# A change to a kernel

A Trainium2 kernel in raw Bass. Each change is traced through the code before it is run; then its result is given, and at the end why.

## The inputs

From the reference program:

~~~python
kernel_name = 'mk_gps_d1_gnn_r32_2ffeb4'
~~~

The reference program's inputs, by name, type and shape:

~~~text
x: float32 [512, 1024]
src: int32 [8192]
dst: int32 [8192]
L0_gnn_W_hh: float32 [2048, 1024]
L0_gnn_b_hh: float32 [1024]
L0_gnn_W_oo: float32 [2048, 1024]
L0_gnn_b_oo: float32 [1024]
L0_gnn_W_ho: float32 [2048, 1024]
L0_gnn_b_ho: float32 [1024]
L0_gnn_W_a: float32 [1024, 1]
L0_gnn_b_a: float32 [1]
L0_gnn_W_hn: float32 [2048, 1024]
L0_gnn_b_hn: float32 [1024]
L0_gnn_W_on: float32 [2048, 1024]
L0_gnn_b_on: float32 [1024]
L0_mix_w_qkv: float32 [1024, 3072]
L0_mix_b_qkv: float32 [3072]
L0_mix_w_proj: float32 [1024, 1024]
L0_mix_b_proj: float32 [1024]
L0_ffn_ln1_g: float32 [1024]
L0_ffn_ln1_b: float32 [1024]
L0_ffn_w1: float32 [128, 1024]
L0_ffn_b1: float32 [128]
L0_ffn_ln2_g: float32 [128]
L0_ffn_ln2_b: float32 [128]
L0_ffn_w2: float32 [1024, 128]
L0_ffn_b2: float32 [1024]
~~~

## The kernel

This version passes the check below. Parts that the changes do not touch are left out, as marked.

~~~python
import numpy as np
import concourse.bass as bass
from concourse import mybir
F32 = mybir.dt.float32
F32R = mybir.dt.float32r
BF16 = mybir.dt.bfloat16
FP16 = mybir.dt.float16
I32 = mybir.dt.int32
U32 = mybir.dt.uint32
ALU = mybir.AluOpType
ACT = mybir.ActivationFunctionType
AX = mybir.AxisListType
RMAX = bass.bass_isa.ReduceOp.max
RADD = bass.bass_isa.ReduceOp.add
P = 128
N = 512
D = 1024
H = 128
HEADS = 16
HD = D // HEADS
MT = N // P
KT = D // P
CW = 512
HALF = KT * CW // 2
E = 8192
ET = E // P
E_HH, E_OO = 256, 1280
T_HO = (E - E_HH - E_OO) // P
T_OO = E_OO // P
LN_EPS = 1e-5
ROUND = 12582912.0
NEG = -3.0e38
TABLES = 8
(HN0, HN1, HHT0, HHB0, HHT1, HHB1, K0, V0, K1, V1, Q0, Q1, ON0, ON1, PR0, PR1,
 BHN0, BHN1, BON0, BON1) = range(TABLES, TABLES + 20)
CHUNKS = TABLES + 20
BIASED = [c for c in range(TABLES) if c % 4 < 2] + [HN0, HN1, HHT0, HHT1, K0, V0, K1, V1, ON0, ON1, PR0, PR1]
STORED = list(range(TABLES)) + [HN0, HN1, ON0, ON1, PR0, PR1]
HH = (HHT0, HHB0, HHT1, HHB1)
ROWS = {c: list(range(MT)) for c in range(CHUNKS)}
ROWS.update({c: [0] for c in (HN0, HN1, BHN0, BHN1)})
ROWS.update({c: [1, 2, 3] for c in (ON0, ON1, BON0, BON1)})
ROWS.update({c: [0, 1] for c in HH})
FIRST = {}
_n = 0
for _c in range(CHUNKS):
    FIRST[_c] = _n
    _n += len(ROWS[_c])
T_GATHERED = T_HO + T_OO
PAIRS = {4: 2, 5: 2, 6: 2, 7: 2, HN0: 0, HN1: 1, HHT0: 1, HHB0: 1, HHT1: 1, HHB1: 1, K0: 2, V0: 3, K1: 2, V1: 3,
         Q0: 2, Q1: 2, ON0: 2, ON1: 2, PR0: 0}
assert sum(PAIRS.values()) * 2 <= T_GATHERED
PAIRS[PR0] = T_GATHERED // 2 - sum(PAIRS.values())
SLOTS = 6
HEAD = 4
POWERS = [(0, "r1"), (0, "r2"), (1, "r1"), (1, "r2"), (0, "r3"), (2, "r1"), (2, "r2"), (1, "r3"),
          (3, "r1"), (3, "r2"), (2, "r3"), (3, "r3")]
USES = [("k", a, j) for a in range(2) for j in range(4)] + [("q", 0, j) for j in range(4)] + \
       [("q", 1, 0), ("q", 1, 1), ("q", 1, 2), ("z", 0, 0), ("z", 0, 1), ("q", 1, 3), ("z", 0, 2), ("z", 0, 3)] + \
       [("z", 1, j) for j in range(4)]
ATTEND = {(Q1, 2): [(0, 0), (0, 1)], (Q1, 3): [(0, 2), (0, 3)], (ON0, 2): [(1, 0), (1, 1)], (ON1, 0): [(1, 2), (1, 3)]}
DEN8 = {(Q1, 0): 0, (ON0, 0): 1}
def build(nc, x, src, dst, wt, bias_rows, bq, w_a, b_a, ln1_g, ln1_b, w1, b1, ln2_g, ln2_b, w2, b2, out):
    xn_d = nc.dram_tensor("xn_scratch", (MT, P, D), F32, kind="Internal").ap()
    table_d = nc.dram_tensor("edge_tables", (2 * 2 * N, D), F32, kind="Internal").ap()
    table_tiles = table_d.rearrange("(b m p) d -> b m p d", m=MT, p=P)
    top_d = nc.dram_tensor("node_top", (MT, P, D), F32, kind="Internal").ap()
    mix_d = nc.dram_tensor("mix_out", (MT, P, D), F32, kind="Internal").ap()
    place = [16512]
    def region(nbytes):
        at = place[0]
        place[0] += (nbytes + 31) // 32 * 32
        assert place[0] <= 229344, place[0]
        return at
    def sb(name, shape, dt, at=None):
        size = int(np.prod(shape[1:])) * mybir.dt.size(dt)
        return nc.alloc_sbuf_tensor_at(name, shape, dt, offset=region(size) if at is None else at)
# ... lines 78 to 98 left out
    other = sb("other_node", [P, 2, N], BF16, at_edge + 4096)
# ... lines 100 to 141 left out
    m_bc = sb("max_bc", [P, N], F32, at_run + 2048)
    den_tmp = sb("den_tmp", [P, N], F32, at_run)
    rden = sb("rden", [P, N], F32, at_run + 2048)
    iota = sb("iota", [P, N], FP16)
# ... lines 146 to 160 left out
    dst_f = sb("dst_f", [P, ET], F32)
# ... lines 162 to 166 left out
    mx_e = sb("max_of_edge", [P, ET], F32)
# ... lines 168 to 185 left out
    bank = [nc.alloc_psum_tensor(f"bank{i}", [P, CW], F32) for i in range(8)]
    def sem(name):
        return nc.alloc_semaphore(name)
# ... lines 189 to 192 left out
    bias_loaded = sem("bias_loaded")
# ... lines 194 to 202 left out
    xT_lo_done = sem("xT_lo_done")
    w_hi_done = sem("w_hi_done")
    w_lo_done = sem("w_lo_done")
    bias_hi_done = sem("bias_hi_done")
    bias_lo_done = sem("bias_lo_done")
    prod_ready = sem("prod_ready")
    evac_done = sem("evac_done")
# ... lines 210 to 239 left out
    max_done = sem("max_done")
    mx_gathered = sem("mx_gathered")
# ... lines 242 to 280 left out
    xT, feat_src, feat_dst = ([[t[:, k, :] for k in range(KT)] for t in pair]
                              for pair in ((xT_hi, xT_lo), (feat_src_hi, feat_src_lo), (feat_dst_hi, feat_dst_lo)))
    oT = [[t[:, :] for t in half] for half in (oT_hi, oT_lo)]
    ZT = [hot_z[:, k % 2, :] for k in range(KT)]
    def f32(ap):
        return ap.bitcast(F32)
    def use_of(kind, a, j):
        return USES.index((kind, a, j))
    def bias_no(c):
        return sum(b < c for b in BIASED)
    def evac_no(c, i):
        return FIRST[c] + i + 1 - sum(len(ROWS[b]) for b in HH if b < c)
# ... lines 293 to 305 left out
    def stored_no(c):
        return sum(len(ROWS[b]) for b in STORED if b < c)
# ... lines 308 to 310 left out
    def _(sp):
        for m in range(MT):
            sp.dma_start(x_in[:, m, :], x[m]).then_inc(x_loaded[m], 16)
        def load_half(c, h):
            sp.dma_start(raw[:, h, :], wt[c, :, h * HALF:(h + 1) * HALF]).then_inc(raw_loaded[h], 16)
        def load_bias(b):
            for row in (0, 32):
                sp.dma_start(b_raw[row:row + 1, :], bias_rows[b]).then_inc(bias_loaded, 16)
        def store(n_tile, slot, dram):
            sp.wait_ge(evac_done, n_tile + HEAD)
            sp.dma_start(dram, stage[:, slot, :]).then_inc(stage_stored[slot], 16)
        load_half(0, 0)
        load_half(0, 1)
        sp.wait_ge(dve_consts, 1)
        load_bias(0)
        sp.dma_start(w1_raw[:, :], w1).then_inc(w12_loaded, 16)
        sp.dma_start(w2_raw[:, :, :], w2).then_inc(w12_loaded, 16)
        for h in range(2):
            sp.wait_ge(w_lo_done, h + 1)
            load_half(1, h)
        sp.wait_ge(bias_lo_done, 1)
        load_bias(1)
        for m in range(MT):
            sp.wait_ge(xn_ready, m + 1)
            sp.dma_start(xn_d[m], xn[:, m, :]).then_inc(xn_stored, 16)
        with sp.Fori(0, TABLES // 4) as i:
            for cc in range(4):
                c = i * 4 + cc
                for h in range(2):
                    sp.wait_ge(w_lo_done, i * 8 + (2 * (cc + 1) + h + 1))
                    load_half(c + 2, h)
                if cc >= 2:
                    sp.wait_ge(bias_lo_done, i * 2 + cc)
                    load_bias(i * 2 + cc)
                for m in range(MT):
                    store(i * 16 + (4 * cc + m + 1), m % 2,
                          table_tiles[i * 2 + cc // 2, m, :, (cc % 2) * CW:(cc % 2 + 1) * CW])
        for c in range(TABLES, PR1 + 1):
            if c + 2 <= BHN1:
                if c + 2 == BHN1:
                    break
                for h in range(2):
                    sp.wait_ge(w_lo_done, 2 * (c + 1) + h + 1)
                    load_half(c + 2, h)
                if c + 2 in BIASED:
                    sp.wait_ge(bias_lo_done, bias_no(c + 2))
                    load_bias(bias_no(c + 2))
            if c in STORED:
                dram = mix_d if c in (PR0, PR1) else top_d
                col = 0 if c in (HN0, ON0, PR0) else CW
                for i, m in enumerate(ROWS[c]):
                    s = (stored_no(c) + i) % 2
                    store(evac_no(c, i), s, dram[m, :, col:col + CW])
        for i, m in enumerate(ROWS[PR1]):
            store(evac_no(PR1, i), (stored_no(PR1) + i) % 2, mix_d[m, :, CW:D])
        sp.wait_ge(prod_ready, FIRST[BHN0] + HEAD)
        sp.wait_ge(xn_stored, 16 * MT)
        for m in range(MT):
            sp.dma_start(xn_raw[:, m, :], xn_d[m]).then_inc(xnr_loaded, 16)
        for c in (BHN1, BON0):
            for h in range(2):
                sp.wait_ge(w_lo_done, 2 * (c - 1) + h + 1)
                load_half(c, h)
        for s in range(2):
            sp.wait_ge(stage_stored[s], 16 * (stored_no(PR1 + 1) // 2))
        sp.wait_ge(xn_lo_done, MT)
        for m in range(MT):
# ... lines 378 to 388 left out
        for h in range(2):
            sp.wait_ge(w_lo_done, 2 * BON0 + h + 1)
            load_half(BON1, h)
        for m in range(MT):
# ... lines 393 to 396 left out
    def _(pool):
# ... lines 398 to 427 left out
        for s in range(2):
            pool.wait_ge(stage_stored[s], 16 * (4 * MT // 2))
        def gather(s, index, rows, landed, op=ALU.bypass):
            pool.indirect_dma_start(
                rows_sum[:, s, :], None, table_d[0:rows, :],
                bass.IndirectOffsetOnAxis(ap=index.bitcast(U32), axis=0), compute_op=op,
            ).then_inc(landed[s], 16)
        HB = SLOTS // 2
        with pool.Fori(0, T_HO // SLOTS) as i:
            for b in range(2):
                pool.wait_ge(edge_dot, i * SLOTS + (HB * (b + 1) - SLOTS + 8))
                pool.sem_inc(pool_turn, 1)
                pool.tensor_copy(idx_now[:, b, 0, :], src_row[:, bass.ds(i * SLOTS + HB * b, HB)]).then_inc(idx_copied, 1)
                pool.tensor_copy(idx_now[:, b, 1, :], dst_row[:, bass.ds(i * SLOTS + HB * b, HB)]).then_inc(idx_copied, 1)
                pool.wait_ge(idx_copied, i * 4 + 2 * (b + 1))
                pool.sem_inc(pool_turn, 1)
# ... lines 444 to 454 left out
        first = T_HO // SLOTS * SLOTS
        for t in range(first, T_GATHERED + 1):
            if t == T_HO:
                for s in range(2):
                    pool.wait_ge(stage_stored[s], 16 * (TABLES * MT // 2))
            if t < T_GATHERED:
                pool.wait_ge(edge_dot, t + 1 - SLOTS + 8)
                gather(t % SLOTS, src_row[:, t:t + 1], 2 * N if t < T_HO else 4 * N, src_landed)
            if t > first:
                pool.wait_ge(src_landed[(t - 1) % SLOTS], 16 * ((t - 1) // SLOTS + 1))
                gather((t - 1) % SLOTS, dst_row[:, t - 1:t], 2 * N if t - 1 < T_HO else 4 * N, dst_added, ALU.add)
        pool.wait_ge(edge_max, ET)
        pool.partition_all_reduce(m_bc[:, :], run[:, :], P, RMAX).then_inc(max_done, 1)
        for m in range(MT):
            pool.wait_ge(xn_hi_done, m + 1)
# ... lines 470 to 473 left out
        def power(n):
            pool.wait_ge(rstd_asked, n + MT + 1)
            m, which = POWERS[n]
            src_c, dst_c = {"r1": (0, 1), "r2": (2, 3), "r3": (8, 9)}[which]
            pool.tensor_tensor(sm[:, dst_c, m:m + 1], sm[:, src_c, m:m + 1], nhalf[:, 0:1], ALU.pow).then_inc(rstd_done, 1)
        for n, (m, which) in enumerate(POWERS):
# ... lines 480 to 485 left out
    def _(act):
# ... lines 487 to 493 left out
        def step(ins):
            steps[0] += 1
            ins.then_inc(act_step, 1)
            act.wait_ge(act_step, steps[0])
        def split_hi(loaded, prod, slot, bias=None):
            act.wait_ge(prod_ready, prod)
            for h in range(2):
                act.wait_ge(raw_loaded[h], loaded)
                act.activation(w_hi[:, slot, h * HALF:(h + 1) * HALF], raw[:, h, :], ACT.Copy).then_inc(w_hi_done, 1)
            if bias is not None:
                n, bs = bias
                act.wait_ge(bias_loaded, n * 32 + 32)
                act.activation(b_hl[0:64, bs, :], b_raw[0:64, :], ACT.Copy).then_inc(bias_hi_done, 1)
        def split_chunk(c):
            split_hi(16 * (c + 1), FIRST[c - 1] + HEAD, c % 2, (bias_no(c), bias_no(c) % 2) if c in BIASED else None)
        act.wait_ge(dve_consts, 1)
# ... lines 510 to 513 left out
        def evac_stage(n, slot, free, b):
            act.wait_ge(prod_ready, n + 1 + HEAD)
            if not (isinstance(free, int) and free == 0):
                act.wait_ge(stage_stored[slot], free)
            act.activation(stage[:, slot, :], bank[b][:, :], ACT.Copy).then_inc(evac_done, 1)
        def four_tables(i):
            for cc in range(4):
                nb = {3: i * 2 + 2, 0: i * 2 + 1}.get(cc)
                split_hi(i * 64 + 16 * (cc + 2), i * 16 + (4 * cc + HEAD), (cc + 1) % 2,
                         None if nb is None else (nb, {3: 0, 0: 1}[cc]))
                for m in range(MT):
                    evac_stage(i * 16 + (4 * cc + m), m % 2, i * 128 + 16 * ((4 * cc + m) // 2), m)
        four_tables(0)
        with act.Fori(1, TABLES // 4) as i:
            four_tables(i)
        def split_feat(side):
            dest = (feat_src_hi, feat_dst_hi)[side]
            act.wait_ge(feat_psum, side + 1)
            for b in range(4):
                act.activation(dest[:, 2 * b:2 * b + 2, :].rearrange("p k e -> p (k e)"), bank[4 + b][:, :], ACT.Copy).then_inc(feat_hi_done, 1)
        def copy_mlp_weights():
            for n, (b, dest) in enumerate(((4, w1T[:, :, :].rearrange("p k h -> p (k h)")), (5, w2T[:, :]))):
                act.wait_ge(wqT_psum, n + 1)
                act.activation(dest, bank[b][:, :].bitcast(BF16), ACT.Copy).then_inc(wqT_done, 1)
        def positive_part(c, i, use, dest, **by):
            t, ps = tmp[:, use % 2, :], bank[bank_of[c, i]][:, :]
            act.wait_ge(prod_ready, FIRST[c] + i + 1 + HEAD)
            if use >= 2:
                act.wait_ge(tmp_used, use - 1)
            neg = by.get("neg", 0.0)
            step(act.activation(t, ps, ACT.Relu, scale=-1.0, bias=neg))
            act.activation(dest, ps, ACT.Relu, bias=by.get("pos", 0.0)).then_inc(evac_done, 1)
            act.activation(t, t, ACT.Exp, scale=-1.0).then_inc(kq_exp_done, 1)
        def copy_kv(a):
            act.wait_ge(kv_psum, a + 1)
            act.wait_ge(kv_cleared, 1)
            pv = bank[6][:, :].rearrange("p (j e) -> p j e", j=4)
            for g in range(2):
                r = slice(64 * g, 64 * g + 64)
                act.activation(kvb[r, 4 * a:4 * a + 4, r], pv[r, :, r], ACT.Copy).then_inc(kvb_done, 1)
        def attend(a, j):
            u = use_of("z", a, j)
            act.wait_ge(att_psum, 4 * a + j + 1)
            act.wait_ge(tmp_used, u - 1)
            act.activation(tmp[:, u % 2, :], bank[6][:, :], ACT.Copy).then_inc(zb_copied, 1)
            act.wait_ge(tmp_used, u + 1)
            act.activation(oT_hi[4 * a + j][:, :], qT[a][:, j, :], ACT.Copy).then_inc(oT_hi_done, 1)
        act.wait_ge(dve_consts, 2)
        for c in range(TABLES, BHN0):
            if c + 1 < BHN0:
                split_chunk(c + 1)
            if c == HN0:
                split_feat(0)
            for i, m in enumerate(ROWS[c]):
                n = FIRST[c] + i
                if c in (K0, K1):
                    a = (c - K0) // 2
                    if a:
                        act.wait_ge(kv_psum, 1)
                    positive_part(c, i, use_of("k", a, m), kbuf[:, m, :])
                elif c in (V0, V1):
                    act.wait_ge(prod_ready, n + 1 + HEAD)
                    act.activation(vbuf[:, m, :], bank[bank_of[c, i]][:, :], ACT.Copy).then_inc(evac_done, 1)
                elif c in (Q0, Q1):
                    a = int(c == Q1)
                    if a:
                        act.wait_ge(kv_psum, 2)
                    pair = 4 * a + i
                    positive_part(c, i, use_of("q", a, i), qT[a][:, i, :], neg=nbq[:, pair:pair + 1], pos=bq_sb[:, pair:pair + 1])
                elif c not in HH:
                    s = stored_no(c) + i
                    evac_stage(n, s % 2, 16 * (s // 2), bank_of[c, i])
                for a, j in ATTEND.get((c, i), ()):
                    attend(a, j)
            if c == HN1:
                split_feat(1)
            if c == HHB1:
                copy_mlp_weights()
            if c == V0:
                copy_kv(0)
            if c == V1:
                copy_kv(1)
        split_chunk(BHN0)
        act.wait_ge(ex_asked, 1)
        act.activation(ex[:, :], ex[:, :], ACT.Exp).then_inc(ex_done, 1)
        for m in range(MT):
            act.wait_ge(xnr_loaded, 16 * MT)
            act.activation(xn_hi[:, m, :], xn_raw[:, m, :], ACT.Copy).then_inc(xn_hi_done, 1)
        split_chunk(BHN1)
        act.wait_ge(A_psum, 1)
        for s in range(MT):
# ... lines 605 to 610 left out
        def copy_qT(m):
            act.wait_ge(qT_psum, m + 1)
            act.activation(q8T[m][:, :, :].rearrange("p k h -> p (k h)"), bank[4][:, :].bitcast(BF16), ACT.Copy).then_inc(qT_done, 1)
        def gelu(m):
            act.wait_ge(y_read, m + 1)
            act.activation(y1[m][:, :], y1[m][:, :], ACT.Gelu).then_inc(gelu_done, 1)
        def copy_q2T(m):
            act.wait_ge(q2T_psum, m + 1)
            act.activation(q2T[m][:, :], bank[6][:, 0:P // 2].bitcast(BF16), ACT.Copy).then_inc(q2T_done, 1)
# ... lines 620 to 632 left out
    def _(dve):
        steps = [0]
        asked = [0]
        def step(ins):
            steps[0] += 1
            ins.then_inc(dve_step, 1)
            dve.wait_ge(dve_step, steps[0])
        def ask(ins):
            asked[0] += 1
            ins.then_inc(rstd_asked, 1)
            return asked[0]
# ... lines 644 to 657 left out
        def normalise(m):
            dve.wait_ge(rstd_done, m + 1)
            v, y, a, r = (sm[:, i, m:m + 1] for i in range(4))
            step(dve.tensor_tensor(a, y, y, ALU.mult))
            step(dve.tensor_tensor(a, a, v, ALU.mult))
            step(dve.tensor_scalar(a, a, -0.5, 1.5, ALU.mult, ALU.add))
            step(dve.tensor_tensor(r, y, a, ALU.mult))
            dve.tensor_scalar(xn[:, m, :], x_in[:, m, :], mv[:, m, 0:1], r, ALU.subtract, ALU.mult).then_inc(xn_ready, 1)
        for m in range(MT):
            dve.wait_ge(x_loaded[m], 16)
# ... lines 668 to 674 left out
        def split_lo(hi_count, slot, bias=None):
            for h in range(2):
                dve.wait_ge(w_hi_done, hi_count + h)
                dve.tensor_tensor(w_lo[:, slot, h * HALF:(h + 1) * HALF], raw[:, h, :],
                                  f32(w_hi[:, slot, h * HALF:(h + 1) * HALF]), ALU.subtract).then_inc(w_lo_done, 1)
            if bias is not None:
                n, bs = bias
                dve.wait_ge(bias_hi_done, n + 1)
                dve.tensor_tensor(b_hl[32:64, bs, :], b_raw[32:64, :], f32(b_hl[32:64, bs, :]), ALU.subtract).then_inc(bias_lo_done, 1)
        def split_chunk(c):
            split_lo(2 * c + 1, c % 2, (bias_no(c), bias_no(c) % 2) if c in BIASED else None)
        split_chunk(0)
        for k in range(KT):
            dve.wait_ge(xT_hi_done, k + 1)
            dve.tensor_tensor(xT_lo[:, k, :], bank[k][:, :], f32(xT_hi[:, k, :]), ALU.subtract).then_inc(xT_lo_done, 1)
        split_chunk(1)
        dve.wait_ge(small_loaded, 16 * 5)
        dve.tensor_scalar(nbq[:, :], bq_sb[:, :], -1.0, None, ALU.mult).then_inc(dve_consts, 1)
        dve.tensor_copy(src_f[:, :], src_i[:, :])
        step(dve.tensor_copy(dst_f[:, :], dst_i[:, :]))
# ... lines 695 to 715 left out
        def edge_pair(t):
            for u in range(2):
                s = (t + u) % SLOTS
                mask_others(t + u)
                dve.wait_ge(dst_added[s], 16 * ((t + u) // SLOTS + 1))
                dve.scalar_tensor_tensor(out=rows_sum[:, s, :], in0=rows_sum[:, s, :], scalar=0.0, in1=wa_bc[:, :], op0=ALU.max, op1=ALU.mult,
                                         accum_out=logit[:, t + u:t + u + 1]).then_inc(edge_dot, 1)
            for u in range(2):
                dve.wait_ge(edge_dot, t + u + 9)
                take_max(t + u)
        def mask_others(t):
            dve.tensor_scalar(other[:, t % 2, :], iota[:, :], dst_f[:, t:t + 1], NEG, ALU.not_equal, ALU.mult).then_inc(edge_mask, 1)
        def take_max(t):
            k = order_of_max[0] = order_of_max[0] + 1
            dve.wait_ge(edge_mask, k)
            dve.scalar_tensor_tensor(out=run[:, :], in0=other[:, t % 2, :], scalar=logit[:, t:t + 1], in1=run[:, :],
                                     op0=ALU.add, op1=ALU.max).then_inc(edge_max, 1)
            dve.wait_ge(edge_max, k)
        order_of_max = [0]
        next_pair = [0]
        def edge_work(c, between=()):
            between = list(between)
            for i in range(PAIRS.get(c, 0)):
                edge_pair(2 * next_pair[0])
                next_pair[0] += 1
                share = -(-len(between) // (PAIRS[c] - i))
                for w in between[:share]:
                    w()
                del between[:share]
            for w in between:
                w()
        def split_feat(side):
            dest, hi = ((feat_src_lo, feat_src_hi), (feat_dst_lo, feat_dst_hi))[side]
            for b in range(4):
                dve.wait_ge(feat_hi_done, 4 * side + b + 1)
                two = (slice(None), slice(2 * b, 2 * b + 2), slice(None))
                dve.tensor_tensor(dest[two].rearrange("p k e -> p (k e)"), bank[4 + b][:, :],
                                  f32(hi[two]).rearrange("p k e -> p (k e)"), ALU.subtract).then_inc(feat_lo_done, 1)
        def hh_logits(half, i):
            c = (HHB0, HHB1)[half]
            dve.wait_ge(prod_ready, FIRST[c] + i + 1 + HEAD)
            dve.scalar_tensor_tensor(out=other[:, i, :], in0=bank[bank_of[c, i]][:, :], scalar=0.0,
                                     in1=wa_bc[:, half * CW:(half + 1) * CW], op0=ALU.max, op1=ALU.mult,
                                     accum_out=logit_hh[:, half, i:i + 1]).then_inc(hh_read, 1)
            dve.wait_ge(hh_read, 2 * half + i + 1)
        def finish_hh():
            dve.wait_ge(hh_read, 4)
            step(dve.tensor_tensor(logit[:, T_GATHERED:ET], logit_hh[:, 0, :], logit_hh[:, 1, :], ALU.add))
            for t in (T_GATHERED, T_GATHERED + 1):
                mask_others(t)
            for t in (T_GATHERED, T_GATHERED + 1):
                take_max(t)
        dve.wait_ge(consts_ready, 5)
        for c in range(4, TABLES):
            split_chunk(c + 1)
            edge_work(c)
        def add_kq(kind, a, j):
            u = use_of(kind, a, j)
            n_exp = {("k", 0): 0, ("k", 1): 4, ("q", 0): 8, ("q", 1): 12}[kind, a] + j
            dest = kbuf[:, j, :] if kind == "k" else qT[a][:, j, :]
            dve.wait_ge(kq_exp_done, n_exp + 1)
            dve.tensor_tensor(dest, dest, tmp[:, u % 2, :], ALU.add).then_inc(tmp_used, 1)
        def spread_ks(a):
            dve.wait_ge(kv_psum, a + 1)
            for g in range(2):
                r = slice(64 * g, 64 * g + 64)
                dve.tensor_copy(ks8[r, 32 * a + g:32 * a + g + 31:10], bank[7][r, 0:8:2]).then_inc(ks_done, 1)
        def attend(a, j):
            u = use_of("z", a, j)
            dve.wait_ge(zb_copied, 4 * a + j + 1)
            dve.tensor_tensor(qT[a][:, j, :], bank[4 + j % 2][:, :], tmp[:, u % 2, :], ALU.mult).then_inc(tmp_used, 1)
            dve.wait_ge(oT_hi_done, 4 * a + j + 1)
            dve.tensor_tensor(oT_lo[4 * a + j][:, :], qT[a][:, j, :], f32(oT_hi[4 * a + j][:, :]), ALU.subtract).then_inc(oT_lo_done, 1)
        def invert_den(a):
            dve.wait_ge(den8_psum, a + 1)
            if a:
                dve.wait_ge(att_psum, 4)
            step(dve.tensor_scalar(rz, bank[7][0:8, :], 1e-8, None, ALU.add))
            dve.reciprocal(rz, rz).then_inc(rz_done, 1)
        for c in range(TABLES, PR1 + 1):
            if c + 1 < BHN0:
                split_chunk(c + 1)
            work = []
            if c == HN0:
                split_feat(0)
            if c == HHT0:
                split_feat(1)
            if c in (HHB0, HHB1):
                work = [lambda i=i, half=int(c == HHB1): hh_logits(half, i) for i in range(2)]
            if c == K0:
                finish_hh()
                dve.memset(kvb[:, :, :], 0.0).then_inc(kv_cleared, 1)
            if c in (K0, K1):
                work = [lambda j=j, a=(c - K0) // 2: add_kq("k", a, j) for j in range(4)]
            if c == K1:
                spread_ks(0)
            if c == Q0:
                spread_ks(1)
                work = [lambda j=j: add_kq("q", 0, j) for j in range(4)]
            if c == Q1:
                work = [lambda: add_kq("q", 1, 0), lambda: invert_den(0), lambda: add_kq("q", 1, 1), lambda: add_kq("q", 1, 2),
                        lambda: attend(0, 0), lambda: attend(0, 1), lambda: add_kq("q", 1, 3), lambda: attend(0, 2), lambda: attend(0, 3)]
            if c == ON0:
                work = [lambda: invert_den(1), lambda: attend(1, 0), lambda: attend(1, 1)]
            if c == ON1:
                work = [lambda: attend(1, 2), lambda: attend(1, 3)]
            edge_work(c, work)
        dve.wait_ge(max_done, 1)
        dve.sem_inc(mx_gathered, 2)
        with dve.Fori(0, ET // 4) as i:
            for u in range(4):
                dve.wait_ge(mx_gathered, i * 4 + (u + 1))
                dve.scalar_tensor_tensor(out=other[:, u % 2, :], in0=iota[:, :], scalar=dst_f[:, bass.ds(i * 4 + u, 1)],
                                         in1=m_bc[:, :], op0=ALU.is_equal, op1=ALU.mult,
                                         accum_out=mx_e[:, bass.ds(i * 4 + u, 1)]).then_inc(mx_gathered, 1)
        dve.wait_ge(mx_gathered, ET + 2)
        step(dve.tensor_scalar(logit[:, :], logit[:, :], ba_sb[:, 0:1], None, ALU.add))
        step(dve.tensor_scalar(mx_e[:, :], mx_e[:, :], ba_sb[:, 0:1], None, ALU.add))
        dve.tensor_tensor(ex[:, :], logit[:, :], mx_e[:, :], ALU.subtract).then_inc(ex_asked, 1)
        dve.wait_ge(ex_done, 1)
        step(dve.tensor_copy(ex16[:, :], ex[:, :]))
        step(dve.tensor_copy(ex_hi[:, :], ex16[:, :]))
        step(dve.tensor_tensor(ex_lo[:, :], ex[:, :], ex_hi[:, :], ALU.subtract))
        def hot_rows(t, s):
            dve.wait_ge(hot_used, t + 1)
            dve.tensor_scalar(hot_src[:, s, :], iota[:, :], src_f[:, bass.ds(t, 1)], None, ALU.is_equal).then_inc(hot_done, 1)
            dve.tensor_scalar(hot_hi[:, s, :], iota[:, :], dst_f[:, bass.ds(t, 1)], ex_hi[:, bass.ds(t, 1)], ALU.is_equal, ALU.mult).then_inc(hot_done, 1)
            dve.tensor_scalar(hot_lo[:, s, :], iota[:, :], dst_f[:, bass.ds(t, 1)], ex_lo[:, bass.ds(t, 1)], ALU.is_equal, ALU.mult).then_inc(hot_done, 1)
        with dve.Fori(0, 2) as i:
            for s in range(2):
                hot_rows(i * 2 + s, s)
        split_chunk(BHN0)
        with dve.Fori(2, 6) as i:
            for s in range(2):
                hot_rows(i * 2 + s, s)
        split_chunk(BHN1)
        with dve.Fori(6, ET // 2) as i:
            for s in range(2):
                hot_rows(i * 2 + s, s)
        for s in range(MT):
            dve.wait_ge(A_hi_done, s + 1)
# ... lines 857 to 860 left out
        for k in range(KT):
            dve.wait_ge(z_psum, k + 1)
            if k >= 2:
                dve.wait_ge(z_lo_done, k - 1)
            dve.tensor_tensor(ZT[k], bank[1 + k % 3][:, :], rden[:, :], ALU.mult).then_inc(z_scaled, 1)
            dve.wait_ge(z_hi_done, k + 1)
            dve.tensor_tensor(xT_lo[:, k, :], ZT[k], f32(xT_hi[:, k, :]), ALU.subtract).then_inc(z_lo_done, 1)
        dve.wait_ge(top_loaded, 16 * MT)
        def finish_rows(q):
            m, c = divmod(q, 2)
            col = c * CW
            t, d = top[:, m, col:col + CW], x2[:, m, col:col + CW]
            dve.wait_ge(prod_ready, FIRST[BHN0] + q + 1 + HEAD)
            dve.wait_ge(xm_done, m + 1)
            dve.tensor_tensor(t, bank[q % 3][:, :], t, ALU.add).then_inc(bot_evac, 1)
            dve.wait_ge(bot_evac, q + 1)
            dve.scalar_tensor_tensor(out=d, in0=t, scalar=0.0, in1=d, op0=ALU.max, op1=ALU.add).then_inc(dve_step, 1)
            steps[0] += 1
        def small(i, m):
            return sm[:, i, m:m + 1]
        def rstd_wait(n):
            dve.wait_ge(rstd_done, n)
        def quantise(h, amax_col, scale_col, back_col, m, which, dest):
            step(dve.tensor_reduce(small(amax_col, m), h, AX.X, ALU.max, apply_absolute_value=True))
            step(dve.tensor_scalar(small(amax_col, m), small(amax_col, m), 1e-5, None, ALU.max))
            step(dve.reciprocal(small(scale_col, m), small(amax_col, m)))
            step(dve.tensor_scalar(small(scale_col, m), small(scale_col, m), 127.0, None, ALU.mult))
            dve.tensor_scalar(small(back_col, m), small(amax_col, m), wback[:, which:which + 1], None, ALU.mult)
            step(dve.tensor_scalar(h, h, small(scale_col, m), ROUND, ALU.mult, ALU.add))
            return dve.tensor_scalar(dest, h, ROUND + 127.0, ROUND, ALU.min, ALU.subtract)
        def mlp_in(m):
# ... lines 892 to 898 left out
            dve.scalar_tensor_tensor(out=h, in0=x2[:, m, :], scalar=mv[:, m, 0:1], in1=g1_bc[:, :], op0=ALU.subtract,
                                     op1=ALU.mult).then_inc(x2_done, 1)
            rstd_wait(n)
            step(dve.tensor_tensor(small(2, m), small(1, m), small(1, m), ALU.mult))
# ... lines 903 to 921 left out
        def mlp_out(m):
            dve.wait_ge(xb_done, m + 1)
            for c in range(2):
                col = slice(c * CW, (c + 1) * CW)
                dve.wait_ge(o_psum, 2 * m + c + 1)
                dve.scalar_tensor_tensor(out=hbuf[:, m, col], in0=bank[7 if c == 0 else 3][:, :], scalar=small(12, m),
                                         in1=x2[:, m, col], op0=ALU.mult, op1=ALU.add).then_inc(o_done, 1)
        finish_rows(0)
        split_chunk(BON0)
# ... lines 931 to 951 left out
    def _(pe):
# ... lines 953 to 961 left out
        def split_product(dest, pairs, start, stop):
            last = None
            for i, (lh, ll, rh, rl) in enumerate(pairs):
                last_one = stop and i == len(pairs) - 1
                pe.matmul(dest, lh, rh, start=start and i == 0, stop=False)
                pe.matmul(dest, lh, rl, start=False, stop=False)
                last = pe.matmul(dest, ll, rh, start=False, stop=last_one)
            return last
        def rows_product(b, slot, m, lhs_hi, lhs_lo, bias_slot=None, start=True, stop=True, each_k=None):
            if bias_slot is not None:
                pe.matmul(bank[b][:, :], ones_b[:, :], b_hl[0:64, bias_slot, :], start=True, stop=False)
            for k in range(KT):
                if each_k:
                    each_k(k)
                pair = (lhs_hi[k][:, m * P:(m + 1) * P], lhs_lo[k][:, m * P:(m + 1) * P],
                        w_hi[:, slot, k * CW:(k + 1) * CW], w_lo[:, slot, k * CW:(k + 1) * CW])
                last = split_product(bank[b][:, :], [pair], start and bias_slot is None and k == 0, stop and k == KT - 1)
            return last
        with pe.Fori(0, TABLES // 4) as i:
            for cc in range(4):
                pe.wait_ge(w_lo_done, i * 8 + 2 * (cc + 1))
                if cc < 2:
                    pe.wait_ge(bias_lo_done, i * 2 + (cc + 1))
                for m in range(MT):
                    pe.wait_ge(evac_done, i * 16 + (4 * cc + m + 1))
                    if cc == 0 and m == 0:
                        pe.wait_ge(xT_lo_done, 4)
                    rows_product(m, cc % 2, m, *xT, cc if cc < 2 else None,
                                 each_k=(lambda k: pe.wait_ge(xT_lo_done, k + 1)) if cc == 0 and m == 0 else None).then_inc(prod_ready, 1)
        def transpose_feat(side):
            pe.wait_ge(feat_gathered, 64)
            if side:
                pe.wait_ge(feat_lo_done, 4)
            for k in range(KT):
                for u in range(2):
                    ins = pe.transpose(bank[4 + k // 2][:, (k % 2) * E_HH + u * P:(k % 2) * E_HH + (u + 1) * P],
                                       feat_raw[:, side, u, k * P:(k + 1) * P], ident[:, :])
            ins.then_inc(feat_psum, 1)
        def transpose_mlp_weights():
            pe.wait_ge(feat_lo_done, 8)
            pe.wait_ge(wq_done, 2)
            for k in range(KT):
                last = pe.transpose(bank[4][:, :].bitcast(BF16)[:, k * P:(k + 1) * P], w1T[:, k, :], ident16[:, :])
            last.then_inc(wqT_psum, 1)
            for k in range(KT):
                last = pe.transpose(bank[5][:, :].bitcast(BF16)[:, k * P:(k + 1) * P], w2T[:, k * H:(k + 1) * H], ident16[:, :])
            last.then_inc(wqT_psum, 1)
        def kv_product(a):
            pe.wait_ge(tmp_used, use_of("k", a, 3) + 1)
            pe.wait_ge(evac_done, evac_no((V0, V1)[a], 3) + HEAD)
            if a:
                pe.wait_ge(kvb_done, 2)
# ... lines 1014 to 1021 left out
        def den8(a):
            pe.wait_ge(tmp_used, use_of("q", a, 3) + 1)
            pe.wait_ge(ks_done, 4)
            if a:
                pe.wait_ge(rz_done, 1)
            for j in range(4):
                pair = 4 * a + j
                last = pe.matmul(bank[7][0:8, :], ks8[:, 8 * pair:8 * pair + 8], qT[a][:, j, :], start=j == 0, stop=j == 3)
            last.then_inc(den8_psum, 1)
        def attend(a, j):
            n = 4 * a + j
            if j == 0:
                pe.wait_ge(rz_done, a + 1)
                pe.wait_ge(kvb_done, 4)
                if a == 0:
                    pe.wait_ge(wqT_done, 2)
            if j >= 2:
                pe.wait_ge(tmp_used, use_of("z", a, j - 2) + 1)
            if n >= 1:
                pe.wait_ge(zb_copied, n)
            pe.matmul(bank[4 + j % 2][:, :], kvb[:, n, :], qT[a][:, j, :], start=True, stop=True)
            pe.matmul(bank[6][:, :], sel8[:, j, :], rz, start=True, stop=True).then_inc(att_psum, 1)
        def free(c, i):
            reader = bank_free[c, i]
            if reader:
                pe.wait_ge(*((hh_read, reader[1]) if reader[0] == "hh" else (evac_done, reader[1] + HEAD)))
        transpose_feat(0)
        for c in range(TABLES, BHN0):
            slot = c % 2
            pe.wait_ge(w_lo_done, 2 * (c + 1))
            if c in BIASED:
                pe.wait_ge(bias_lo_done, bias_no(c) + 1)
            if c == PR0:
                pe.wait_ge(oT_lo_done, KT)
            if c == HHT0:
                pe.wait_ge(feat_lo_done, 4)
            if c == HHB0:
                pe.wait_ge(feat_lo_done, 8)
            lhs = {PR0: oT, PR1: oT, HHT0: feat_src, HHT1: feat_src, HHB0: feat_dst, HHB1: feat_dst}.get(c, xT)
            for i, m in enumerate(ROWS[c]):
                b = bank_of[c, i]
                free(c, i)
                if c in (Q0, Q1):
                    pairs = [(w_hi[:, slot, k * CW + i * P:k * CW + (i + 1) * P], w_lo[:, slot, k * CW + i * P:k * CW + (i + 1) * P],
                              xT_hi[:, k, :], xT_lo[:, k, :]) for k in range(KT)]
                    last = split_product(bank[b][:, :], pairs, True, True)
                else:
                    last = rows_product(b, slot, m, *lhs, bias_no(c) % 2 if c in BIASED else None,
                                        start=c not in (HHB0, HHB1), stop=c not in (HHT0, HHT1))
                last.then_inc(prod_ready, 1)
                if (c, i) in DEN8:
                    den8(DEN8[c, i])
                for a, j in ATTEND.get((c, i), ()):
                    attend(a, j)
            if c == HN1:
                transpose_feat(1)
            if c == HHB1:
                transpose_mlp_weights()
            if c == V0:
                kv_product(0)
            if c == V1:
                kv_product(1)
        pe.wait_ge(tmp_used, use_of("z", 1, 3) + 1)
        for s in range(MT):
            pe.matmul(bank[4 + s][:, :], zeros[:, :], iota[:, :], start=True, stop=True)
        with pe.Fori(0, ET // 2) as i:
            for u in range(2):
                pe.wait_ge(hot_done, i * 6 + 3 * (u + 1))
# ... lines 1090 to 1092 left out
                last.then_inc(hot_used, 1)
        pe.matmul(bank[7][:, :], zeros[:, :], iota[:, :], start=False, stop=True, skip_group_check=True).then_inc(A_psum, 1)
        pe.wait_ge(evac_done, evac_no(PR1, 3) + HEAD)
        for s in range(MT):
            pe.wait_ge(A_lo_done, s + 1)
# ... lines 1098 to 1120 left out
        def down(m):
            pe.wait_ge(q2_ready, m + 1)
            if m >= 1:
                pe.wait_ge(q2T_done, m)
            pe.transpose(bank[6][:, 0:P // 2].bitcast(BF16), q2[m][:, :], ident16[:, :]).then_inc(q2T_psum, 1)
            pe.wait_ge(q2T_done, m + 1)
            for c in range(2):
                if m >= 1:
                    pe.wait_ge(o_done, 2 * m + c - 1)
                pe.matmul(bank[7 if c == 0 else 3][:, :], q2T[m][:, :], w2T[:, c * CW:(c + 1) * CW], start=True, stop=True).then_inc(o_psum, 1)
        def bottoms(m):
            for c in range(2):
                q = 2 * m + c
                chunk = ((BHN0, BHN1) if m == 0 else (BON0, BON1))[c]
                pe.wait_ge(w_lo_done, 2 * (chunk + 1))
                if q >= 3:
                    pe.wait_ge(bot_evac, q - 2)
                rows_product(q % 3, chunk % 2, m, *xT).then_inc(prod_ready, 1)
        bottoms(0)
        bottoms(1)
# ... lines 1141 to 1151 left out
def kernel(**inputs):
    import concourse.bacc as bacc
    from concourse.bass_utils import run_bass_kernel_spmd
    def arr(name):
        return np.ascontiguousarray(inputs[name])
    def chunk(w, col):
        return w[:, col:col + CW].reshape(KT, P, CW).transpose(1, 0, 2).reshape(P, KT * CW)
    def halves(w):
        return [w[0:D], w[D:2 * D]]
    chunks = []
    for kind in ("ho", "oo"):
        for w in halves(arr(f"L0_gnn_W_{kind}")):
            chunks += [chunk(w, 0), chunk(w, CW)]
    qkv = arr("L0_mix_w_qkv")
    wq, wk, wv = qkv[:, 0:D], qkv[:, D:2 * D], qkv[:, 2 * D:3 * D]
    hn, on, pr = halves(arr("L0_gnn_W_hn")), halves(arr("L0_gnn_W_on")), arr("L0_mix_w_proj")
    hh = halves(arr("L0_gnn_W_hh"))
    chunks += [chunk(hn[0], 0), chunk(hn[0], CW), chunk(hh[0], 0), chunk(hh[1], 0), chunk(hh[0], CW), chunk(hh[1], CW),
               chunk(wk, 0), chunk(wv, 0), chunk(wk, CW), chunk(wv, CW), chunk(wq, 0), chunk(wq, CW),
               chunk(on[0], 0), chunk(on[0], CW), chunk(pr, 0), chunk(pr, CW),
               chunk(hn[1], 0), chunk(hn[1], CW), chunk(on[1], 0), chunk(on[1], CW)]
    bqkv = arr("L0_mix_b_qkv")
    b_hn, b_on, b_pr = arr("L0_gnn_b_hn"), arr("L0_gnn_b_on"), arr("L0_mix_b_proj")
    bk, bv = bqkv[D:2 * D], bqkv[2 * D:3 * D]
    rows = []
    for kind in ("ho", "oo"):
        b = arr(f"L0_gnn_b_{kind}")
        rows += [b[0:CW], b[CW:D]]
    b_hh = arr("L0_gnn_b_hh")
    rows += [b_hn[0:CW], b_hn[CW:D], b_hh[0:CW], b_hh[CW:D], bk[0:CW], bv[0:CW], bk[CW:D], bv[CW:D],
             b_on[0:CW], b_on[CW:D], b_pr[0:CW], b_pr[CW:D]]
    def edge_cols(name):
        e = arr(name)
        e = np.concatenate([e[E_HH + E_OO:], e[E_HH:E_HH + E_OO], e[:E_HH]])
        return np.ascontiguousarray(e.reshape(ET, P).T)
    laid = {
        "x": arr("x").reshape(MT, P, D),
        "src": edge_cols("src"),
        "dst": edge_cols("dst"),
        "wt": np.stack(chunks),
        "bias_rows": np.stack(rows).reshape(len(BIASED), 1, CW),
        "bq": np.ascontiguousarray(bqkv[0:D].reshape(KT, P).T),
        "w_a": arr("L0_gnn_W_a").reshape(D),
# ... lines 1195 to 1205 left out
    args = {n: nc.dram_tensor(f"in_{n}", a.shape, mybir.dt.from_np(a.dtype), kind="ExternalInput").ap() for n, a in laid.items()}
    out = nc.dram_tensor("out_x", (MT, P, D), F32, kind="ExternalOutput").ap()
# ... lines 1208 to 1211 left out
~~~

## The check

Each version is built for the chip and then run in the instruction-level simulator with its race detector on. The run must end, and the outputs must be finite and agree with the reference within bounds. A version can fail by a data race, a semaphore race, a deadlock, NaN or inf, wrong values, a read of memory that it has not written, or a refusal by the build. The simulator fills memory that was never written with NaN and refuses most reads of bytes that still belong to an earlier tile.

## Change 1, to the kernel above

~~~diff
--- before.py
+++ after.py
@@ -31,10 +31,10 @@
 ROUND = 12582912.0
 NEG = -3.0e38
 TABLES = 8
-(HN0, HN1, HHT0, HHB0, HHT1, HHB1, K0, V0, K1, V1, Q0, Q1, ON0, ON1, PR0, PR1,
+(HHT0, HHB0, HHT1, HHB1, K0, HN0, V0, HN1, K1, V1, Q0, Q1, ON0, ON1, PR0, PR1,
  BHN0, BHN1, BON0, BON1) = range(TABLES, TABLES + 20)
 CHUNKS = TABLES + 20
-BIASED = [c for c in range(TABLES) if c % 4 < 2] + [HN0, HN1, HHT0, HHT1, K0, V0, K1, V1, ON0, ON1, PR0, PR1]
+BIASED = [c for c in range(TABLES) if c % 4 < 2] + [HHT0, HHT1, K0, HN0, V0, HN1, K1, V1, ON0, ON1, PR0, PR1]
 STORED = list(range(TABLES)) + [HN0, HN1, ON0, ON1, PR0, PR1]
 HH = (HHT0, HHB0, HHT1, HHB1)
 ROWS = {c: list(range(MT)) for c in range(CHUNKS)}
@@ -47,10 +47,9 @@
     FIRST[_c] = _n
     _n += len(ROWS[_c])
 T_GATHERED = T_HO + T_OO
-PAIRS = {4: 2, 5: 2, 6: 2, 7: 2, HN0: 0, HN1: 1, HHT0: 1, HHB0: 1, HHT1: 1, HHB1: 1, K0: 2, V0: 3, K1: 2, V1: 3,
-         Q0: 2, Q1: 2, ON0: 2, ON1: 2, PR0: 0}
-assert sum(PAIRS.values()) * 2 <= T_GATHERED
-PAIRS[PR0] = T_GATHERED // 2 - sum(PAIRS.values())
+PAIRS = {4: 2, 5: 2, 6: 2, 7: 2, HHT0: 1, HHB0: 1, HHT1: 1, HHB1: 1, K0: 3, V0: 3, HN1: 1, K1: 3, V1: 3, Q0: 3, Q1: 3}
+assert sum(PAIRS.values()) * 2 == T_GATHERED
+MAXIMA = {ON1: (0, 16), PR0: (16, 40), PR1: (40, ET)}
 SLOTS = 6
 HEAD = 4
 POWERS = [(0, "r1"), (0, "r2"), (1, "r1"), (1, "r2"), (0, "r3"), (2, "r1"), (2, "r2"), (1, "r3"),
@@ -523,14 +522,14 @@
                          None if nb is None else (nb, {3: 0, 0: 1}[cc]))
                 for m in range(MT):
                     evac_stage(i * 16 + (4 * cc + m), m % 2, i * 128 + 16 * ((4 * cc + m) // 2), m)
-        four_tables(0)
-        with act.Fori(1, TABLES // 4) as i:
-            four_tables(i)
         def split_feat(side):
             dest = (feat_src_hi, feat_dst_hi)[side]
             act.wait_ge(feat_psum, side + 1)
             for b in range(4):
                 act.activation(dest[:, 2 * b:2 * b + 2, :].rearrange("p k e -> p (k e)"), bank[4 + b][:, :], ACT.Copy).then_inc(feat_hi_done, 1)
+        four_tables(0)
+        split_feat(0)
+        four_tables(1)
         def copy_mlp_weights():
             for n, (b, dest) in enumerate(((4, w1T[:, :, :].rearrange("p k h -> p (k h)")), (5, w2T[:, :]))):
                 act.wait_ge(wqT_psum, n + 1)
@@ -560,14 +559,13 @@
             act.activation(oT_hi[4 * a + j][:, :], qT[a][:, j, :], ACT.Copy).then_inc(oT_hi_done, 1)
         act.wait_ge(dve_consts, 2)
         for c in range(TABLES, BHN0):
-            if c + 1 < BHN0:
-                split_chunk(c + 1)
-            if c == HN0:
-                split_feat(0)
+            split_chunk(c + 1)
+            if c == HHT0:
+                split_feat(1)
             for i, m in enumerate(ROWS[c]):
                 n = FIRST[c] + i
                 if c in (K0, K1):
-                    a = (c - K0) // 2
+                    a = int(c == K1)
                     if a:
                         act.wait_ge(kv_psum, 1)
                     positive_part(c, i, use_of("k", a, m), kbuf[:, m, :])
@@ -585,15 +583,12 @@
                     evac_stage(n, s % 2, 16 * (s // 2), bank_of[c, i])
                 for a, j in ATTEND.get((c, i), ()):
                     attend(a, j)
-            if c == HN1:
-                split_feat(1)
             if c == HHB1:
                 copy_mlp_weights()
             if c == V0:
                 copy_kv(0)
             if c == V1:
                 copy_kv(1)
-        split_chunk(BHN0)
         act.wait_ge(ex_asked, 1)
         act.activation(ex[:, :], ex[:, :], ACT.Exp).then_inc(ex_done, 1)
         for m in range(MT):
@@ -766,6 +761,7 @@
             for t in (T_GATHERED, T_GATHERED + 1):
                 take_max(t)
         dve.wait_ge(consts_ready, 5)
+        split_feat(0)
         for c in range(4, TABLES):
             split_chunk(c + 1)
             edge_work(c)
@@ -792,12 +788,19 @@
                 dve.wait_ge(att_psum, 4)
             step(dve.tensor_scalar(rz, bank[7][0:8, :], 1e-8, None, ALU.add))
             dve.reciprocal(rz, rz).then_inc(rz_done, 1)
+        def take_maxima(first, end):
+            if first == 0:
+                dve.wait_ge(max_done, 1)
+                dve.sem_inc(mx_gathered, 2)
+            with dve.Fori(first // 4, end // 4) as i:
+                for u in range(4):
+                    dve.wait_ge(mx_gathered, i * 4 + (u + 1))
+                    dve.scalar_tensor_tensor(out=other[:, u % 2, :], in0=iota[:, :], scalar=dst_f[:, bass.ds(i * 4 + u, 1)],
+                                             in1=m_bc[:, :], op0=ALU.is_equal, op1=ALU.mult,
+                                             accum_out=mx_e[:, bass.ds(i * 4 + u, 1)]).then_inc(mx_gathered, 1)
         for c in range(TABLES, PR1 + 1):
-            if c + 1 < BHN0:
-                split_chunk(c + 1)
+            split_chunk(c + 1)
             work = []
-            if c == HN0:
-                split_feat(0)
             if c == HHT0:
                 split_feat(1)
             if c in (HHB0, HHB1):
@@ -806,7 +809,7 @@
                 finish_hh()
                 dve.memset(kvb[:, :, :], 0.0).then_inc(kv_cleared, 1)
             if c in (K0, K1):
-                work = [lambda j=j, a=(c - K0) // 2: add_kq("k", a, j) for j in range(4)]
+                work = [lambda j=j, a=int(c == K1): add_kq("k", a, j) for j in range(4)]
             if c == K1:
                 spread_ks(0)
             if c == Q0:
@@ -820,14 +823,8 @@
             if c == ON1:
                 work = [lambda: attend(1, 2), lambda: attend(1, 3)]
             edge_work(c, work)
-        dve.wait_ge(max_done, 1)
-        dve.sem_inc(mx_gathered, 2)
-        with dve.Fori(0, ET // 4) as i:
-            for u in range(4):
-                dve.wait_ge(mx_gathered, i * 4 + (u + 1))
-                dve.scalar_tensor_tensor(out=other[:, u % 2, :], in0=iota[:, :], scalar=dst_f[:, bass.ds(i * 4 + u, 1)],
-                                         in1=m_bc[:, :], op0=ALU.is_equal, op1=ALU.mult,
-                                         accum_out=mx_e[:, bass.ds(i * 4 + u, 1)]).then_inc(mx_gathered, 1)
+            if c in MAXIMA:
+                take_maxima(*MAXIMA[c])
         dve.wait_ge(mx_gathered, ET + 2)
         step(dve.tensor_scalar(logit[:, :], logit[:, :], ba_sb[:, 0:1], None, ALU.add))
         step(dve.tensor_scalar(mx_e[:, :], mx_e[:, :], ba_sb[:, 0:1], None, ALU.add))
@@ -841,11 +838,7 @@
             dve.tensor_scalar(hot_src[:, s, :], iota[:, :], src_f[:, bass.ds(t, 1)], None, ALU.is_equal).then_inc(hot_done, 1)
             dve.tensor_scalar(hot_hi[:, s, :], iota[:, :], dst_f[:, bass.ds(t, 1)], ex_hi[:, bass.ds(t, 1)], ALU.is_equal, ALU.mult).then_inc(hot_done, 1)
             dve.tensor_scalar(hot_lo[:, s, :], iota[:, :], dst_f[:, bass.ds(t, 1)], ex_lo[:, bass.ds(t, 1)], ALU.is_equal, ALU.mult).then_inc(hot_done, 1)
-        with dve.Fori(0, 2) as i:
-            for s in range(2):
-                hot_rows(i * 2 + s, s)
-        split_chunk(BHN0)
-        with dve.Fori(2, 6) as i:
+        with dve.Fori(0, 6) as i:
             for s in range(2):
                 hot_rows(i * 2 + s, s)
         split_chunk(BHN1)
@@ -977,17 +970,6 @@
                         w_hi[:, slot, k * CW:(k + 1) * CW], w_lo[:, slot, k * CW:(k + 1) * CW])
                 last = split_product(bank[b][:, :], [pair], start and bias_slot is None and k == 0, stop and k == KT - 1)
             return last
-        with pe.Fori(0, TABLES // 4) as i:
-            for cc in range(4):
-                pe.wait_ge(w_lo_done, i * 8 + 2 * (cc + 1))
-                if cc < 2:
-                    pe.wait_ge(bias_lo_done, i * 2 + (cc + 1))
-                for m in range(MT):
-                    pe.wait_ge(evac_done, i * 16 + (4 * cc + m + 1))
-                    if cc == 0 and m == 0:
-                        pe.wait_ge(xT_lo_done, 4)
-                    rows_product(m, cc % 2, m, *xT, cc if cc < 2 else None,
-                                 each_k=(lambda k: pe.wait_ge(xT_lo_done, k + 1)) if cc == 0 and m == 0 else None).then_inc(prod_ready, 1)
         def transpose_feat(side):
             pe.wait_ge(feat_gathered, 64)
             if side:
@@ -997,6 +979,17 @@
                     ins = pe.transpose(bank[4 + k // 2][:, (k % 2) * E_HH + u * P:(k % 2) * E_HH + (u + 1) * P],
                                        feat_raw[:, side, u, k * P:(k + 1) * P], ident[:, :])
             ins.then_inc(feat_psum, 1)
+        def four_tables(i):
+            for cc in range(4):
+                pe.wait_ge(w_lo_done, i * 8 + 2 * (cc + 1))
+                if cc < 2:
+                    pe.wait_ge(bias_lo_done, i * 2 + (cc + 1))
+                for m in range(MT):
+                    pe.wait_ge(evac_done, i * 16 + (4 * cc + m + 1))
+                    if i == 0 and cc == 0 and m == 0:
+                        pe.wait_ge(xT_lo_done, 4)
+                    rows_product(m, cc % 2, m, *xT, cc if cc < 2 else None,
+                                 each_k=(lambda k: pe.wait_ge(xT_lo_done, k + 1)) if i == 0 and cc == 0 and m == 0 else None).then_inc(prod_ready, 1)
         def transpose_mlp_weights():
             pe.wait_ge(feat_lo_done, 8)
             pe.wait_ge(wq_done, 2)
@@ -1045,7 +1038,10 @@
             reader = bank_free[c, i]
             if reader:
                 pe.wait_ge(*((hh_read, reader[1]) if reader[0] == "hh" else (evac_done, reader[1] + HEAD)))
+        four_tables(0)
         transpose_feat(0)
+        four_tables(1)
+        transpose_feat(1)
         for c in range(TABLES, BHN0):
             slot = c % 2
             pe.wait_ge(w_lo_done, 2 * (c + 1))
@@ -1073,8 +1069,6 @@
                     den8(DEN8[c, i])
                 for a, j in ATTEND.get((c, i), ()):
                     attend(a, j)
-            if c == HN1:
-                transpose_feat(1)
             if c == HHB1:
                 transpose_mlp_weights()
             if c == V0:
@@ -1166,8 +1160,8 @@
     wq, wk, wv = qkv[:, 0:D], qkv[:, D:2 * D], qkv[:, 2 * D:3 * D]
     hn, on, pr = halves(arr("L0_gnn_W_hn")), halves(arr("L0_gnn_W_on")), arr("L0_mix_w_proj")
     hh = halves(arr("L0_gnn_W_hh"))
-    chunks += [chunk(hn[0], 0), chunk(hn[0], CW), chunk(hh[0], 0), chunk(hh[1], 0), chunk(hh[0], CW), chunk(hh[1], CW),
-               chunk(wk, 0), chunk(wv, 0), chunk(wk, CW), chunk(wv, CW), chunk(wq, 0), chunk(wq, CW),
+    chunks += [chunk(hh[0], 0), chunk(hh[1], 0), chunk(hh[0], CW), chunk(hh[1], CW),
+               chunk(wk, 0), chunk(hn[0], 0), chunk(wv, 0), chunk(hn[0], CW), chunk(wk, CW), chunk(wv, CW), chunk(wq, 0), chunk(wq, CW),
                chunk(on[0], 0), chunk(on[0], CW), chunk(pr, 0), chunk(pr, CW),
                chunk(hn[1], 0), chunk(hn[1], CW), chunk(on[1], 0), chunk(on[1], CW)]
     bqkv = arr("L0_mix_b_qkv")
@@ -1178,7 +1172,7 @@
         b = arr(f"L0_gnn_b_{kind}")
         rows += [b[0:CW], b[CW:D]]
     b_hh = arr("L0_gnn_b_hh")
-    rows += [b_hn[0:CW], b_hn[CW:D], b_hh[0:CW], b_hh[CW:D], bk[0:CW], bv[0:CW], bk[CW:D], bv[CW:D],
+    rows += [b_hh[0:CW], b_hh[CW:D], bk[0:CW], b_hn[0:CW], bv[0:CW], b_hn[CW:D], bk[CW:D], bv[CW:D],
              b_on[0:CW], b_on[CW:D], b_pr[0:CW], b_pr[CW:D]]
     def edge_cols(name):
         e = arr(name)
~~~

### Trace

1. Hunks in order.
 - Chunk numbers change: HHT0=8, HHB0=9, HHT1=10, HHB1=11, K0=12, HN0=13, V0=14, HN1=15, K1=16, V1=17, Q0=18, Q1=19, ON0=20 to PR1=23, BHN0=24. `BIASED` is reordered.
 - `PAIRS` is rewritten; `MAXIMA` is new.
 - ScalarE: the `four_tables` loop is unrolled, with `split_feat(0)` between the halves and `split_feat(1)` at HHT0; `split_chunk(BHN0)` moves into the loop; `a=int(c == K1)`.
 - VectorE: `split_feat(0)` before chunk 4; `take_maxima` in three parts (`other`, `mx_e`, `mx_gathered`); the BHN0 split moves earlier; the first two hot loops merge.
 - TensorE: `four_tables(i)` unrolled; `transpose_feat` after each half (banks 4-7).
 - Host: chunk and bias rows reordered.
 - The SP block does not appear in the diff.

2. Constants. T_HO = (8192-256-1280)/128 = 52 and T_OO = 10, so T_GATHERED = 62. `PAIRS` sums to 8+4+3+3+1+3+3+3+3 = 31, and 31*2 = 62, so the assert holds. The host chunk order hh0 top, hh0 bottom, hh1 top, hh1 bottom, wk, hn, wv, hn, wk, wv matches chunks 8 to 17. The host bias rows 4 to 11 (hh, hh, k, hn, v, hn, k, v) match `bias_no`: HHT0 4, HHT1 5, K0 6, HN0 7, V0 8, HN1 9, K1 10, V1 11. The host side is consistent.

3. Feature transposes. Do banks 4-7 conflict with the tables? Tables use `bank[m]` with m 0..3. The xT data read from banks 4-7 is finished, since the first table product waits `xT_lo_done` up to 8. `transpose_feat(1)` waits `feat_lo_done` 4, and each VectorE subtract waits `feat_hi_done`, so all readers of side 0 are done. ScalarE reads side 0 after `four_tables(0)`; VectorE's `split_feat(0)` precedes chunk 5's split, and TensorE's second half needs chunk 4's low part first. The line that issues that split, the `feat_raw` gather, `bank_of` and the aliases of `feat_src_hi` are left out. Nothing printed breaks this part.

4. `take_maxima`. The parts cover trips 0-3, 4-9 and 10-15. The seed of 2 is given once, at `first == 0`. Trip i, u waits `mx_gathered >= 4i+u+1`: 1 for the first, 17 at the second part's start, 64 for the last (i=15, u=3), against a total of 66. One operation may overlap its predecessor on the other `other` slot; a slot two operations old is complete. `max_done` needs 64 `edge_max` increments, all issued by the end of Q1, before ON1's part. No cycle appears here.

5. BHN0 split. ScalarE at c=23 waits `prod_ready` FIRST[23]+4, so PR0 is finished with slot 0. SP loads chunk 24 at c=22 after `w_lo_done` 48, which VectorE gives at its c=22. VectorE's ON1 maxima delay this but wait on nothing SP provides. It closes.

6. Bias of chunk 8. ScalarE `four_tables(1)`, cc=3 uses `(nb, slot)` = (4, 0); HHT0 has `bias_no` 4, parity 0. TensorE uses `bias_no(c) % 2` = 0. It agrees.

7. Bias loading on SP. The unchanged table loop runs `if cc >= 2: sp.wait_ge(bias_lo_done, i * 2 + cc); load_bias(i * 2 + cc)`, for the bias of chunk c+2.
 - i=0, cc=2: chunk 4, bias 2. cc=3: chunk 5, bias 3.
 - i=1, cc=2: chunk 8, bias 4.
 - i=1, cc=3: c=7, chunk 9, bias 5.
 Formerly chunk 9 was HN1, biased, number 5. Now chunk 9 is HHB0, which is not in `BIASED`; bias 5 belongs to HHT1, chunk 10. The row is therefore loaded one chunk early. Is it loaded again?

8. The next SP loop at c=8 has `if c + 2 in BIASED: ... load_bias(bias_no(c + 2))`. c+2 = 10 = HHT1 is in `BIASED` and `bias_no(10)` = 5. So `load_bias(5)` runs a second time, writing `b_raw` rows 0 and 32 again. Its wait is `bias_lo_done >= 5`, already required before the first load. Does anything between order the two loads?
 - SP's stores wait `evac_done` up to 36; its chunk-10 loads wait `w_lo_done` 19 and 20, from chunk 9's split, which carries no bias.
 - The first load's completion shows in `bias_loaded`, and only ScalarE's `act.wait_ge(bias_loaded, n * 32 + 32)` reads that. Before chunk 10 its largest value is 160 (n=4), which covers the loads of biases 0 to 4 only.
 Hence no wait on `bias_loaded` orders the first load of bias 5 before the second writes the same two rows. The Trainium skill's DMA page states that two DMAs through the same engine are not ordered and that only a wait on the completion semaphore orders them. Two writes to the same SBUF bytes stand, and their increments of `bias_loaded` are unordered.

9. Consequence at the reader. ScalarE's chunk 10 waits `bias_loaded >= 192`. The first load raises the count from 160 to 192, the second to 224. The wait can be met by the first load alone while the second is writing `b_raw`, which `act.activation(b_hl[0:64, bs, :], b_raw[0:64, :], ...)` then reads. It can also be met by a mixture of increments from the two pairs. VectorE's later read of `b_raw[32:64]` has no further wait on the load.

10. Persistence. For K0, n=6, ScalarE waits 224, which the second copy of bias 5 already gives; the real load of bias 6 waits `bias_lo_done >= 6` and would bring 256. ScalarE may thus read `b_raw` before or during that DMA. Every later bias is one load behind its wait: V1, n=11, waits 384, reached by bias 10's load. Stale bias rows, or reads racing DMA writes, follow wherever the DMA is slower than the weight split.

11. Remaining places, briefly. Stage slots: `stored_no(HN0)` = 32, slot 0, free 256, and SP stores HN0 at c=13 and HN1 at c=15 in that order. `a=int(c == K1)` is right, since K1-K0 is now 4. `finish_hh` at K0 follows HHB1. These close.

12. Weighing. The duplicated `load_bias(5)` does not depend on data: unordered DMA writes to `b_raw` are met first, at SP's c=8. The ambiguous `bias_loaded` wait follows at chunk 10, and stale biases follow from K0. No deadlock arises from it, since the count is too high rather than too low. The forecast is a data race on `b_raw`, with a semaphore race as the nearest alternative.

Verdict before the run: it fails with a data race (chance of passing: 4 in 100).

### Result

The version failed with a semaphore race.

~~~text
SemaphoreRace: Activation (I-1142) waits for semaphore $108 bias_loaded >= 192, which can be met by SP (I-407) (incremented it to 176), SP (I-408) (incremented it to 192) and also by SP (I-448) (incremented it to 208), SP (I-449) (incremented it to 224): on hardware the wait may pass after either.
~~~

## Trying a fix

Steps 7 to 9 found it. The Activation wait `bias_loaded >= 192` is chunk 10's; SP's I-407 and I-408 are bias 5's first load, I-448 and I-449 its second. One load must go; testing `BIASED` in the table loop removes the chunk-9 copy.

~~~diff
--- before.py
+++ after.py
@@ -333,5 +333,5 @@
             sp.wait_ge(xn_ready, m + 1)
             sp.dma_start(xn_d[m], xn[:, m, :]).then_inc(xn_stored, 16)
-        with sp.Fori(0, TABLES // 4) as i:
+        for i in range(TABLES // 4):
             for cc in range(4):
                 c = i * 4 + cc
@@ -339,5 +339,5 @@
                     sp.wait_ge(w_lo_done, i * 8 + (2 * (cc + 1) + h + 1))
                     load_half(c + 2, h)
-                if cc >= 2:
+                if c + 2 in BIASED:
                     sp.wait_ge(bias_lo_done, i * 2 + cc)
                     load_bias(i * 2 + cc)
~~~

Unrolled, the table loop loads biases 2, 3 and 4 for chunks 4, 5 and 8; the later loop loads bias 5 once, after `bias_lo_done >= 5`. The count is then exactly 192 for chunk 10 and 32 more for each later bias, and every load waits for the previous row's readers. Halves and stores keep their counts. The remaining risk is a second fault in the moved transposes or maxima, whose bank table and memory aliases are left out. Chance of passing: 77 in 100.

The patched version passed the check.

The run confirms that with bias 5 loaded once the patched version passes; it was not run on a chip. The patch cures the fault and adds no wait. It gives up SP's table loop as a `Fori`, so that code is unrolled. Skipping `load_bias(5)` in the later loop at c=8 would also leave one load. The forecast's risk in the moved transposes and maxima rested on left-out lines; the check reported no fault there.

## Why change 1 failed

The rule that decides the case is about a wait for at least a count that DMA increments make up: an increment it did not count is safe only when ordered after the wait or after the increments that it counted. The second copy's increments are ordered after neither. The message bears this out.

Before the change, chunk 9 was HN1, which is biased and has number 5, so the table loop's `load_bias(i * 2 + cc)` was that row's only load. Each later load waited for `bias_lo_done`, which VectorE gives only after ScalarE's wait for the row before it.

A chip could be harmed too. The Trainium skill's DMA page says that with two DMAs in flight on one semaphore, the later one's early increments can fill the count before the earlier has fully landed. From K0 on the count also runs one load ahead, so a row's wait can be met without that row's load. Both copies of bias 5 carry the same bytes; a stale later row on a chip was not tried.

The trace in hindsight. Steps 7 to 9 found the cause; the error is in step 12: "unordered DMA writes to `b_raw` are met first". It was assumed that the two writes of rows 0 and 32 would be reported before the wait. Step 9 already had what was needed to forecast a semaphore race: a wait that either of two unordered pairs can meet.

Step 8 also did not notice that both copies read `bias_rows[5]`, so an overlap of the two would change no value; the harm lies in the count and in later loads. Its order rule does stand on the DMA page, but nothing printed shows that the check reports two DMAs of one SP queue as a data race. Step 10's fault, the count one load ahead from K0, goes with the surplus load in the patched version.

To carry over. When chunk numbers are permuted, check every loop that picks its loads by position (`cc >= 2`) against the new membership list, and recount the semaphore for each reader. A surplus load whose increments can reach the same wait, ordered neither after that wait nor after the increments that it counted, makes that wait ambiguous.
